# A change to a kernel

A Trainium2 kernel in raw Bass for eight cores. Each change is traced through the code before it is run; then its result is given, and at the end why.

## The inputs

From the reference program:

~~~python
kernel_name = 'mk_recurrent_d1_jaxref_1024_8ab2b6'
def setup_inputs(seed: int = 0):
    np.random.seed(seed)
    _w = jnp.asarray
    def _L0_attn_setup():
        import jax, jax.numpy as jnp
        import numpy as np
        D_MODEL = 1024
        NUM_HEADS = 16
        D_K = D_MODEL // NUM_HEADS
        ROPE_THETA = 10000.0
        def _apply_rope(t):
            S, dk = (t.shape[-2], t.shape[-1])
            inv_freq = 1.0 / ROPE_THETA ** (jnp.arange(0, dk, 2) / dk)
            angles = jnp.outer(jnp.arange(S), inv_freq)
            cos = jnp.repeat(jnp.cos(angles), 2, axis=-1).astype(t.dtype)
            sin = jnp.repeat(jnp.sin(angles), 2, axis=-1).astype(t.dtype)
            t_even = t[..., 0::2]
            t_odd = t[..., 1::2]
            t_rot = jnp.stack([-t_odd, t_even], axis=-1).reshape(t.shape)
            return t * cos + t_rot * sin
        key = jax.random.key(seed)
        kx, kq, kk, kv, ko = jax.random.split(key, 5)
        B, S = (4, 2048)
        std = (2.0 / (D_MODEL + D_MODEL)) ** 0.5
        def w(k):
            return jax.random.truncated_normal(k, -3.0, 3.0, (D_MODEL, D_MODEL), jnp.float32) * std
        return {'x': jax.random.normal(kx, (B, S, D_MODEL), jnp.float32), 'Wq': w(kq), 'Wk': w(kk), 'Wv': w(kv), 'Wo': w(ko)}
    _L0_attn_in = _L0_attn_setup()
    def _L0_ffn_setup():
        import jax, jax.numpy as jnp
        import numpy as np
        B, S, H, F, G = (8, 2048, 1024, 4096, 128)
        EPS = 1e-05
        def _dequant(q, scales, g):
            K, N = q.shape
            w = (q.astype(jnp.float32) - 128.0).reshape(K // g, g, N) * scales[:, None, :]
            return w.reshape(K, N)
        key = jax.random.key(seed)
        ks = jax.random.split(key, 8)
        x = jax.random.normal(ks[0], (B, S, H), dtype=jnp.float32)
        ln_gamma = jnp.ones((H,), jnp.float32)
        ln_beta = jnp.zeros((H,), jnp.float32)
        fc1_q = jax.random.randint(ks[1], (H, F), 0, 256, dtype=jnp.int32)
        fc2_q = jax.random.randint(ks[2], (F, H), 0, 256, dtype=jnp.int32)
        fc1_scales = jax.random.uniform(ks[3], (H // G, F), jnp.float32) * 0.02 + 0.001
        fc2_scales = jax.random.uniform(ks[4], (F // G, H), jnp.float32) * 0.02 + 0.001
        fc1_bias = jax.random.normal(ks[5], (F,), jnp.float32) * 0.02
        fc2_bias = jax.random.normal(ks[6], (H,), jnp.float32) * 0.02
        return {'x': x, 'ln_gamma': ln_gamma, 'ln_beta': ln_beta, 'fc1_q': fc1_q, 'fc1_scales': fc1_scales, 'fc1_bias': fc1_bias, 'fc2_q': fc2_q, 'fc2_scales': fc2_scales, 'fc2_bias': fc2_bias}
    _L0_ffn_in = _L0_ffn_setup()
    _d = {
        "L0_attn_x": _L0_attn_in["x"],
        "L0_attn_Wq": _L0_attn_in["Wq"],
        "L0_attn_Wk": _L0_attn_in["Wk"],
        "L0_attn_Wv": _L0_attn_in["Wv"],
        "L0_attn_Wo": _L0_attn_in["Wo"],
        "L0_ffn_ln_gamma": _L0_ffn_in["ln_gamma"],
        "L0_ffn_ln_beta": _L0_ffn_in["ln_beta"],
        "L0_ffn_fc1_q": _L0_ffn_in["fc1_q"],
        "L0_ffn_fc1_scales": _L0_ffn_in["fc1_scales"],
        "L0_ffn_fc1_bias": _L0_ffn_in["fc1_bias"],
        "L0_ffn_fc2_q": _L0_ffn_in["fc2_q"],
        "L0_ffn_fc2_scales": _L0_ffn_in["fc2_scales"],
        "L0_ffn_fc2_bias": _L0_ffn_in["fc2_bias"],
    }
    _x0 = _d["L0_attn_x"]
    _d["L0_attn_x"] = jax.random.normal(jax.random.fold_in(jax.random.key(seed), 1), (8, 2048, 1024), dtype=_x0.dtype)
    del _x0
    return _d
~~~

## The kernel

This version passes the check below. Parts that the changes do not touch are left out, as marked.

~~~python
import numpy as np
from contextlib import ExitStack
import concourse.bass as bass
import concourse.mybir as mybir
from concourse.bass_utils import run_bass_kernel_spmd
F32 = mybir.dt.float32
BF16 = mybir.dt.bfloat16
I32 = mybir.dt.int32
AF = mybir.ActivationFunctionType
ALU = mybir.AluOpType
AX = mybir.AxisListType
S = 2048
D = 1024
H = 16
DK = 64
F = 4096
NT = S // 128
NCH = D // 128
NFC = F // 128
NP = H // 2
EPS = 1e-5
LN8 = float(np.log(0.125))
BASE = 16896
TOP = 229344
def fap(t, dims, offset=0):
    return bass.AP(t, offset, [[t.shape[1], 128]] + [list(d) for d in dims])
LEAD = 40.0
LAST_FILL = 147
N_ATT = 48
class Waits:
    def __init__(self, e):
        self.e = e
        self.past = {}
    def wait_ge(self, sem, value):
        if self.past.get(sem.num, 0) < value:
            self.past[sem.num] = value
            self.e.wait_ge(sem, value)
    def at(self, ins, sem, value):
        if self.past.get(sem.num, 0) < value:
            self.past[sem.num] = value
            ins._wait_ge(sem, value)
        return ins
class Plan:
    def __init__(self):
        self.steps = [(m, qg, c) for m in range(NP) for qg in range(4) for c in range(2 * qg + 2)]
        self.front_late()
        self.make_order()
        self.make_steps()
    def front_late(self):
        late = []
        self.front = []
# ... lines 52 to 75 left out
        at = 0.0
        for what, m, part in blocks:
# ... lines 78 to 91 left out
        at = 0.0
# ... lines 93 to 102 left out
    def weight(self, m, qg, c):
        w = 1.8 if c == 2 * qg + 1 else 3.0 if c == 2 * qg else 3.2
        w += 5.5 if c == 0 else 0.5 if c == 1 else 0.0
        return 1.15 * w if m == 0 else w
    def make_steps(self):
        ns = len(self.steps)
        self.fill = {s: [] for s in range(-1, ns)}
        self.due = {s: [] for s in range(ns + 8)}
        self.dq = {}
        self.use = {}
# ... lines 113 to 124 left out
        def begin(key, b):
            self.bank[key] = b
            self.prior[key] = newest[b]
        def end(key, s):
            self.use[key] = len(self.use)
            self.step_of[key] = s
            newest[self.bank[key]] = self.use[key]
        def place(piece, s):
# ... lines 133 to 136 left out
            if piece[0] in "qv":
# ... lines 138 to 149 left out
                self.sq_read[(m, j, tg)] = sq_use
                if m == NP - 1:
                    if j == 1:
                        self.due[s + 3].append(("rope7", tg, 0))
                elif tg == 3:
                    sin = s + (4 if m == 5 else 5)
                    add = max(sin + 2, 20 * (m - 1))
                    self.due[sin].append(("sin", m, j))
                    self.due[sin + 1].append(("cos", m, j))
# ... lines 159 to 162 left out
            if piece[0] == "norm7" or (piece[0] == "norm" and piece != ("norm", 0, 1)):
                sq_use = self.use[piece]
        def fill_to(target, s):
            nonlocal filled
            while pieces and filled + 0.5 * pieces[0][0] <= target:
                cost, piece = pieces.pop(0)
                filled += cost
                place(piece, s)
        fill_to(LEAD, -1)
        done = 0
# ... lines 173 to 187 left out
def build_nc():
    nc = bass.Bass("TRN2", target_bir_lowering=False)
    nc.sbuf_base = TOP
    x_d = nc.dram_tensor("x", [S, D], F32, kind="ExternalInput")
    wq_d = nc.dram_tensor("wq", [NP * 128, D], F32, kind="ExternalInput")
    wk_d = nc.dram_tensor("wk", [NP * 128, D], F32, kind="ExternalInput")
    wv_d = nc.dram_tensor("wv", [D, D], F32, kind="ExternalInput")
    wo_d = nc.dram_tensor("wo", [D, D], F32, kind="ExternalInput")
    gam_d = nc.dram_tensor("ln_gamma", [128, NCH], F32, kind="ExternalInput")
    bet_d = nc.dram_tensor("ln_beta", [128, NCH], F32, kind="ExternalInput")
    q1_d = nc.dram_tensor("fc1_q", [NFC * 128, D], I32, kind="ExternalInput")
    s1_d = nc.dram_tensor("fc1_scales", [NFC, D], F32, kind="ExternalInput")
    b1_d = nc.dram_tensor("fc1_bias", [128, NFC], F32, kind="ExternalInput")
    q2_d = nc.dram_tensor("fc2_q", [F, D], I32, kind="ExternalInput")
    s2_d = nc.dram_tensor("fc2_scales", [NFC, D], F32, kind="ExternalInput")
    b2_d = nc.dram_tensor("fc2_bias", [D], F32, kind="ExternalInput")
    ang_d = nc.dram_tensor("angles", [96, S], F32, kind="ExternalInput")
    idn_d = nc.dram_tensor("ident", [128, 128], F32, kind="ExternalInput")
    msk_d = nc.dram_tensor("cmask", [128, 128], F32, kind="ExternalInput")
    out_d = nc.dram_tensor("out", [S, D], F32, kind="ExternalOutput")
    y_d = nc.dram_tensor("y_spill", [8 * 128, NFC * 256], BF16, kind="Internal")
    w1_d = nc.dram_tensor("w1_deq", [NFC * 128, D], BF16, kind="Internal")
    w2_d = nc.dram_tensor("w2_deq", [F, D], BF16, kind="Internal")
    g2_d = nc.dram_tensor("g2_row", [16, 128], F32, kind="Internal")
    def at(name, cols, dt, off):
        return nc.alloc_sbuf_tensor_at(name, [128, cols], dt, offset=off).ap().tensor
    pos = [BASE]
    def const(name, cols, dt, size):
        off = pos[0]
        pos[0] += (cols * size + 31) // 32 * 32
        return at(name, cols, dt, off)
# ... lines 219 to 244 left out
    def region(size):
        off = pos[0]
        pos[0] += size
        assert pos[0] <= TOP, pos[0]
        return off
    RA, RB, RC = region(32768), region(32768), region(32768)
    RD = region(16384)
    RE = region(20480)
    RF = region(12288)
    RG = region(18432)
    RH = region(8192)
    RI = region(8192)
    RK = region(20480)
# ... lines 258 to 260 left out
    qb = [[at(f"qk{i}{j}", S, BF16, RD + 8192 * i + 4096 * j) for j in range(2)] for i in range(2)]
    raw = [at(f"raw{j}", S, BF16, RE + 4096 * j) for j in range(2)]
    swp = [at(f"swp{j}", S, BF16, RE + 8192 + 4096 * j) for j in range(2)]
    sq = at("sq", S, BF16, RE + 16384)
    pbuf = [at(f"pb{i}", 1024, BF16, RF + 2048 * i) for i in range(6)]
    linv = [at(f"linv{i}", 512, F32, RG + 2048 * i) for i in range(2)]
    wqk = [[at(f"wqk{i}{j}", 1024, BF16, RH + 4096 * i + 2048 * j) for j in range(2)] for i in range(2)]
    cos_t = at("cos_t", S, BF16, RI)
    sin_t = at("sin_t", S, BF16, RI + 4096)
# ... lines 270 to 278 left out
    ang = at("ang_sb", S, F32, RG)
    wave = at("wave_sb", S, BF16, RG + 8192)
# ... lines 281 to 290 left out
    plan = Plan()
    steps = plan.steps
    ns = len(steps)
    n_kt = 2 * ns
    def use(*key):
        return plan.use[key] + 1
    n_use = len(plan.use)
    def last_v(p):
        return use("v", p, 7)
    def bound_no(m, tg=0):
        return m if m < NP - 1 else NP - 1 + tg
    def dq_set(k):
        return k % 3 if k < N_ATT else k % 2
    def dq_loaded(k):
        return 32 * (k // 3 + 1 if k < N_ATT else N_ATT // 3 + 1 + (k - N_ATT) // 2)
    n_jobs = 2 * NFC
    with ExitStack() as es:
        def sem(name):
            return es.enter_context(nc.semaphore(name))
        def sems(name, n):
            return [sem(f"{name}{i}") for i in range(n)]
        ps = [es.enter_context(nc.psum_tensor(f"ps{i}", [128, 1024], F32)) for i in range(4)]
        fb = [ps[3][:, 0:512], ps[3][:, 512:1024]]
        ring = [ps[i][:, 512 * j:512 * (j + 1)] for i in (0, 1) for j in (0, 1)]
        d_x, d_idn, d_msk, d_const, d_ang, d_wave = sems("d_x", 8), sem("d_idn"), sem("d_msk"), sem("d_const"), sem("d_ang"), sem("d_wave")
        d_wqk, d_wv, d_swp, d_swp0, d_swp7 = sems("d_wqk", 2), sems("d_wv", 4), sems("d_swp", 2), sems("d_swp0", 4), sems("d_swp7", 4)
        d_dqin, d_dqout, d_g2row, d_g2rep = sems("d_dqin", 3), sems("d_dqout", 3), sem("d_g2row"), sem("d_g2rep")
        d_w1, d_w2, d_wo, d_yout, d_y = sems("d_w1", 4), sem("d_w2"), sem("d_wo"), sems("d_yout", 3), sems("d_y", 3)
        d_xt, d_out = sems("d_xt", 2), sems("d_out", 2)
        s_set = sem("s_set")
        s_bn, s_ag, s_lnv, s_r1, s_nb, s_xnb, s_T, s_xn = (sem(n) for n in ("s_bn", "s_ag", "s_lnv", "s_r1", "s_nb", "s_xnb", "s_T", "s_xn"))
        s_sin, s_qk0, s_raw0, s_v0, s_v0out, s_sq0, s_cos0, s_rope0 = (sem(n) for n in ("s_sin", "s_qk0", "s_raw0", "s_v0", "s_v0out", "s_sq0", "s_cos0", "s_rope0"))
        s_use, s_evac, s_sq, s_cos, s_rope, s_sq7, s_cos7, s_rope7 = (sem(n) for n in ("s_use", "s_evac", "s_sq", "s_cos", "s_rope", "s_sq7", "s_cos7", "s_rope7"))
        s_run, s_bprod, s_bln, s_bexp, s_stb, s_g2p, s_g2e = (sem(n) for n in ("s_run", "s_bprod", "s_bln", "s_bexp", "s_stb", "s_g2p", "s_g2e"))
        s_sc, s_exp, s_mask, s_val, s_lns, s_li, s_o = (sem(n) for n in ("s_sc", "s_exp", "s_mask", "s_val", "s_lns", "s_li", "s_o"))
        s_dq, s_hg, s_h, s_fc1, s_silu = (sem(n) for n in ("s_dq", "s_hg", "s_h", "s_fc1", "s_silu"))
        s_op, s_fc2, s_res, s_z, s_gate, s_gs, s_fin = (sem(n) for n in ("s_op", "s_fc2", "s_res", "s_z", "s_gate", "s_gs", "s_fin"))
        def sync_prog(e):
            w = Waits(e)
            def load_x(t):
                if t >= 5:
                    w.wait_ge(s_xnb, t - 4)
                e.dma_start(out=xbuf[t % 8][:], in_=x_d[128 * t:128 * (t + 1), :]).then_inc(d_x[t % 8], 16)
            def dq_load(k):
# ... lines 335 to 337 left out
                if k < 3:
                    w.wait_ge(s_xnb, NT)
                    w.wait_ge(s_T, NT)
                    w.wait_ge(d_wave, 128)
                elif k < N_ATT:
                    w.wait_ge(s_dq, k - 2)
                else:
# ... lines 345 to 347 left out
            def dq_store(k):
                wt, c = divmod(k, NFC)
                w.wait_ge(s_dq, k + 1)
                e.dma_start(out=(w1_d, w2_d)[wt][128 * c:128 * (c + 1), :], in_=dqo[dq_set(k)][:]).then_inc(d_dqout[dq_set(k)], 16)
            def load_w1(f):
                w.wait_ge(*((s_use, use("q", NP - 1, 1, 3)) if f < 4 else (s_fc1, 4 * (f - 3))))
                if f < 3:
                    for k in (NFC - 1, NFC - 2, NFC - 3):
                        w.wait_ge(d_dqout[dq_set(k)], 16 * (k // 3 + 1))
                e.dma_start(out=w1t[f % 4][:], in_=w1_d[128 * f:128 * (f + 1), :]).then_inc(d_w1[f % 4], 16)
            def wait_stored():
                for k in (N_ATT - 1, N_ATT - 2, N_ATT - 3):
                    w.wait_ge(d_dqout[dq_set(k)], 16 * (k // 3 + 1))
            def load_y(g):
                if g == 0:
                    w.wait_ge(s_dq, n_jobs)
                    w.wait_ge(d_yout[(NFC - 4) % 3], 16 * ((NFC - 4) // 3 + 1))
                    e.dma_start(out=ybuf[0][:, 0:256 * (NFC - 3)], in_=y_d[0:128, 0:256 * (NFC - 3)]).then_inc(d_y[0], 16)
                    return
                w.wait_ge(*((s_fc1, 4 * NFC) if g < 3 else (s_fc2, 4 * (g - 2))))
                for f in (NFC - 1, NFC - 2, NFC - 3):
                    w.wait_ge(d_yout[f % 3], 16 * (f // 3 + 1))
                e.dma_start(out=ybuf[g % 3][:], in_=y_d[128 * g:128 * (g + 1), :]).then_inc(d_y[g % 3], 16)
            def load_xt(t):
                if t >= 2:
                    w.wait_ge(s_fin, 2 * t - 2)
                w.wait_ge(s_h, NCH)
                w.wait_ge(s_rope7, 4)
                e.dma_start(out=xt[t % 2][:], in_=x_d[128 * t:128 * (t + 1), :]).then_inc(d_xt[t % 2], 16)
            for t in range(5):
                load_x(t)
            e.dma_start(out=ang[0:96, :], in_=ang_d[:]).then_inc(d_ang, 16)
            for t in range(1, NT):
                if t + 4 < NT:
                    load_x(t + 4)
# ... lines 383 to 386 left out
            for s in range(ns):
# ... lines 388 to 395 left out
                if ("g2",) in plan.fill[s]:
                    w.wait_ge(s_evac, use("g2"))
                    e.dma_start(out=g2_d[:], in_=g2b[0:16, :]).then_inc(d_g2row, 16)
                if s == ns - 4:
# ... lines 400 to 433 left out
        def gpsimd_prog(e):
# ... lines 435 to 444 left out
            e.memset(hsel[64:128, 1:2], 1.0).then_inc(s_set, 1)
            def load_wqk(m):
                e.dma_start(out=wqk[m % 2][0][:], in_=wq_d[128 * m:128 * (m + 1), :]).then_inc(d_wqk[m % 2], 16)
                e.dma_start(out=wqk[m % 2][1][:], in_=wk_d[128 * m:128 * (m + 1), :]).then_inc(d_wqk[m % 2], 16)
            def load_wv(p):
                e.dma_start(out=fap(wv[p], [[256, NCH], [1, 256]]),
                            in_=bass.AP(wv_d, 256 * p, [[D, 128], [128 * D, NCH], [1, 256]])).then_inc(d_wv[p], 16)
            def exchange(j, lo, hi, done):
                for a, b in ((0, 32), (32, 0), (64, 96), (96, 64)):
                    e.dma_start(out=swp[j][a:a + 32, lo:hi], in_=raw[j][b:b + 32, lo:hi]).then_inc(done, 16)
            def exchange0(j, tg):
                w.wait_ge(s_raw0, 2 * tg + j + 1)
                exchange(j, 512 * tg, 512 * (tg + 1), d_swp0[tg])
            load_wqk(0)
            load_wv(0)
            for t in range(NT + 3):
# ... lines 461 to 463 left out
                    load_wqk(1)
                if t == 6:
                    w.wait_ge(s_sin, 1)
                    for r in range(0, 128, 32):
                        k = 32 if r % 64 == 0 else 64
                        e.dma_start(out=cos_t[r:r + 32, :], in_=wave[0:32, :]).then_inc(d_wave, 16)
                        e.dma_start(out=sin_t[r:r + 32, :], in_=wave[k:k + 32, :]).then_inc(d_wave, 16)
                for what, a, b in plan.front[t]:
                    if what == "raw":
                        exchange0(a, b)
            exchange0(0, 3)
            exchange0(1, 3)
            for s in range(-1, ns):
                if s in (3, 5, 7):
                    w.wait_ge(s_sc, 2 * s)
                    if s == 3:
                        w.wait_ge(s_qk0, 8)
                        load_wqk(2)
                    else:
                        load_wv(2 if s == 5 else 3)
                for piece in plan.fill[s]:
                    if piece[0] != "q" or piece[4] < NCH - 1:
                        continue
                    _, m, j, tg, _ = piece
                    if m == NP - 1:
                        w.wait_ge(s_evac, use("q", m, j, tg))
                        w.wait_ge(s_rope, 2 * (NP - 3) + j + 1)
                        exchange(j, 512 * tg, 512 * (tg + 1), d_swp7[tg])
                    elif tg == 3:
                        w.wait_ge(s_evac, use("q", m, j, 3))
                        if m > 1:
                            w.wait_ge(s_rope, 2 * (m - 2) + j + 1)
                        else:
                            w.wait_ge(s_rope0, 4)
                        exchange(j, 0, S, d_swp[j])
                        if j == 1 and m + 2 < NP:
                            w.wait_ge(s_use, use("q", m, 1, 3))
                            load_wqk(m + 2)
                if s == 100:
                    w.wait_ge(d_g2row, 16)
                    e.dma_start(out=g2_rep[:], in_=bass.AP(g2_d, 0, [[0, 128], [1, S]])).then_inc(d_g2rep, 16)
# ... lines 505 to 511 left out
        def scalar_prog(e):
            w = Waits(e)
            def stats(t):
                w.wait_ge(s_set, 1)
                w.at(e.activation(lnv[:, t:t + 1], mv[:, 2 * t + 1:2 * t + 2], AF.Ln, bias=eps[:, 0:1]),
                     s_ag, t + 1).then_inc(s_lnv, 1)
                w.at(e.activation(r1[:, t:t + 1], lnv[:, t:t + 1], AF.Exp, scale=-0.5), s_lnv, t + 1).then_inc(s_r1, 1)
            def norm(t):
                if t >= 2:
                    w.wait_ge(s_T, t - 1)
                w.at(e.activation(xnb[t % 2][:], xbuf[t % 8][:], AF.Identity, bias=nb[:, t:t + 1],
                                  scale=r1[:, t:t + 1]), s_nb, t + 1).then_inc(s_xnb, 1)
            def to_xn(t):
                w.at(e.activation(fap(xn, [[S, NCH], [1, 128]], offset=128 * t),
                                  fb[t % 2].bitcast(BF16).rearrange("p (a b) -> p a b", b=128), AF.Copy),
                     s_T, t + 1).then_inc(s_xn, 1)
            for t in range(NT + 2):
# ... lines 529 to 533 left out
                    to_xn(t - 2)
                if t == 6:
                    w.wait_ge(d_ang, 16)
                    e.activation(wave[0:96, :], ang[0:96, :], AF.Sin).then_inc(s_sin, 1)
            w.wait_ge(s_g2p, 2)
            e.activation(lnv[:], g2t[:], AF.Ln, bias=eps[:, 0:1]).then_inc(s_g2e, 1)
            w.wait_ge(s_g2e, 1)
            e.activation(g2t[:], lnv[:], AF.Exp, scale=-0.5).then_inc(s_g2e, 1)
            def bound(r):
                w.wait_ge(s_set, 2)
                w.at(e.activation(nm2[0:1, 3:4], nm2[0:1, 2:3], AF.Ln), s_bprod, r + 1).then_inc(s_bln, 1)
                w.at(e.activation(nm2[0:1, 2:3], nm2[0:1, 3:4], AF.Exp, scale=0.5, bias=ln8[0:1, 0:1]),
                     s_bln, r + 1).then_inc(s_bexp, 1)
            def probs(s, i):
                m, qg, c = steps[s]
                n_done = 2 * s + i
                kt = 2 * c + i
                off = max(0, 128 * (kt - 4 * qg))
                n = 512 - off
                w.wait_ge(s_evac, use("spread7", qg) if m == NP - 1 else use("spread", m))
                bias = negub7[:, qg:qg + 1] if m == NP - 1 else negub[:, m:m + 1]
                w.at(e.activation(fap(pbuf[n_done % 6], [[512, 2], [1, n]], offset=off),
                                  fap(ps[i], [[512, 2], [1, n]], offset=off), AF.Exp, bias=bias, scale=0.125),
                     s_sc, n_done + 1).then_inc(s_exp, 1)
            def inverse_sums(s):
                m, qg, c = steps[s]
                if c < 2 * qg + 1:
                    return
                g = 4 * m + qg
                if g >= 2:
                    w.wait_ge(s_o, g - 1)
                w.at(e.activation(linv[g % 2][:], ps[2][:, 512:1024], AF.Ln), s_val, s + 1).then_inc(s_lns, 1)
                w.at(e.activation(linv[g % 2][:], linv[g % 2][:], AF.Exp, scale=-1.0), s_lns, g + 1).then_inc(s_li, 1)
# ... lines 567 to 590 left out
        def vector_prog(e):
            w = Waits(e)
            def stats(t):
                o = 12 * (t % 2)
                w.at(e.bn_stats(bst[:, o:o + 6], xbuf[t % 8][:, 0:512]), d_x[t % 8], 16 * (t // 8 + 1))
                e.bn_stats(bst[:, o + 6:o + 12], xbuf[t % 8][:, 512:1024]).then_inc(s_bn, 1)
                w.at(e.bn_aggr(mv[:, 2 * t:2 * t + 2], bst[:, o:o + 12]), s_bn, t + 1).then_inc(s_ag, 1)
            def norm(t):
                w.at(e.tensor_scalar(nb[:, t:t + 1], mv[:, 2 * t:2 * t + 1], r1[:, t:t + 1], -1.0, ALU.mult, ALU.mult),
                     s_r1, t + 1).then_inc(s_nb, 1)
            def raw0(j, tg):
                w.at(e.tensor_copy(raw[j][:, 512 * tg:512 * (tg + 1)], ps[2][:, 512 * j:512 * (j + 1)]),
                     s_qk0, 2 * tg + j + 1).then_inc(s_raw0, 1)
            def v0_out(t2):
                w.at(e.tensor_copy(fap(v_tm, [[D, 2], [1, 256]], offset=2 * D * t2),
                                   ps[t2 % 2][:, 0:512].rearrange("p (a b) -> p a b", b=256)),
                     s_v0, t2 + 1).then_inc(s_v0out, 1)
            def square0(tg):
                lo, hi = 512 * tg, 512 * (tg + 1)
                w.at(e.tensor_mul(sq[:, lo:hi], raw[0][:, lo:hi], raw[0][:, lo:hi]), s_raw0, 2 * tg + 2).then_inc(s_sq0, 1)
                e.tensor_mul(sqb[:, lo:hi], raw[1][:, lo:hi], raw[1][:, lo:hi]).then_inc(s_sq0, 1)
            def products(lo, hi, target, s_prod, n, s_sum):
                for j in range(2):
                    e.tensor_mul(swp[j][:, lo:hi], swp[j][:, lo:hi], sin_t[:, lo:hi])
                    e.tensor_mul(raw[j][:, lo:hi], raw[j][:, lo:hi], cos_t[:, lo:hi]).then_inc(s_prod, 1)
                w.at(e.tensor_add(target[0][:, lo:hi], raw[0][:, lo:hi], swp[0][:, lo:hi]), s_prod, 2 * n + 1)
                w.at(e.tensor_add(target[1][:, lo:hi], raw[1][:, lo:hi], swp[1][:, lo:hi]), s_prod, 2 * n + 2).then_inc(s_sum, 1)
            def rope0(tg):
                w.wait_ge(d_swp0[tg], 128)
                w.wait_ge(d_wave, 128)
                products(512 * tg, 512 * (tg + 1), qb[0], s_cos0, tg, s_rope0)
            for t in range(NT + 3):
                if t < NT:
                    stats(t)
# ... lines 625 to 646 left out
            def dequantize(k, out):
                i = dq_set(k)
                w.wait_ge(s_xnb, NT)
                w.wait_ge(s_T, NT)
                w.wait_ge(d_wave, 128)
                if 3 <= k < N_ATT:
                    w.wait_ge(d_dqout[i], 16 * (k // 3))
                w.at(e.scalar_tensor_tensor(out, dqi[i][:], -128.0, dqs[i][:], ALU.add, ALU.mult),
                     d_dqin[i], dq_loaded(k)).then_inc(s_dq, 1)
            def unit_out(m, j, tg):
                n = use("q", m, j, tg)
                lo, hi = 512 * tg, 512 * (tg + 1)
                if m > 1:
                    w.wait_ge(s_rope, 2 * (m - 2) + j + 1)
                else:
                    w.wait_ge(s_rope0, tg + 1)
                w.at(e.tensor_copy(raw[j][:, lo:hi], fb[plan.bank["q", m, j, tg]]), s_use, n).then_inc(s_evac, 1)
                if m < NP - 1 and tg < 3:
                    return
                if plan.sq_read[m, j, tg] is not None:
                    w.wait_ge(s_use, plan.sq_read[m, j, tg] + 1)
                if m == NP - 1:
                    w.at(e.tensor_mul(sq[:, 512 * j:512 * (j + 1)], raw[j][:, lo:hi], raw[j][:, lo:hi]),
                         s_evac, n).then_inc(s_sq7, 1)
                else:
                    w.at(e.tensor_mul(sq[:], raw[j][:], raw[j][:]), s_evac, n).then_inc(s_sq, 1)
            def v_out(p, t2):
                w.at(e.tensor_copy(fap(v_tm, [[D, 2], [1, 256]], offset=2 * D * t2 + 256 * p),
                                   fb[plan.bank["v", p, t2]].rearrange("p (a b) -> p a b", b=256)),
                     s_use, use("v", p, t2)).then_inc(s_evac, 1)
            def norm_out(m, j):
                if j == 0 and m > 0:
                    w.wait_ge(s_use, use("rows", m - 1))
                w.at(e.reduce_max(nm[:, j:j + 1], fb[plan.bank["norm", m, j]], axis=AX.X),
                     s_use, use("norm", m, j)).then_inc(s_evac, 1)
            def norm7_out(tg):
                b = plan.bank["norm7", tg]
                w.at(e.reduce_max(nm7[0:64, tg:tg + 1], ps[3][0:64, 512 * b:512 * (b + 1)], axis=AX.X),
                     s_use, use("norm7", tg)).then_inc(s_evac, 1)
            def bound(r, pair):
                e.tensor_scalar(nm2[0:1, 2:3], pair[:, 0:1], pair[:, 1:2], 1e-18, ALU.mult, ALU.max).then_inc(s_bprod, 1)
                w.at(e.tensor_scalar(stb[0:1, 0:1], nm2[0:1, 2:3], 1.0, -1.0, ALU.add, ALU.mult),
                     s_bexp, r + 1).then_inc(s_stb, 1)
            def rows_out(m):
                n = use("rows", m)
                b = plan.bank["rows", m]
                w.at(e.reduce_max(nm2[0:1, 0:2], ps[3][0:1, 512 * b:512 * b + 256].rearrange("p (a b) -> p a b", b=128),
                                  axis=AX.X), s_use, n).then_inc(s_evac, 1)
                w.wait_ge(s_evac, n)
                bound(m, nm2[0:1, 0:2])
            def rows7_out(tg):
                n = use("rows7", tg)
                b = plan.bank["rows7", tg]
                w.at(e.reduce_max(run7[0:1, 0:2] if tg == 0 else run7[0:1, 2:4],
                                  ps[3][0:1, 512 * b:512 * b + 64].rearrange("p (a b) -> p a b", b=32),
                                  axis=AX.X), s_use, n).then_inc(s_evac, 1)
                w.wait_ge(s_evac, n)
                if tg > 0:
                    e.tensor_max(run7[0:1, 0:2], run7[0:1, 0:2], run7[0:1, 2:4]).then_inc(s_run, 1)
                    w.wait_ge(s_run, tg)
                bound(NP - 1 + tg, run7[0:1, 0:2])
            def spread_out(key, dst):
                w.at(e.tensor_copy(dst, fb[plan.bank[key]][:, 0:1]), s_use, use(*key)).then_inc(s_evac, 1)
            def g2_out():
                w.wait_ge(s_use, use("g2"))
                b = plan.bank["g2",]
                e.tensor_copy(g2b[0:16, :], ps[3][0:16, 512 * b:512 * b + 128]).then_inc(s_evac, 1)
            def filler(piece):
                kind = piece[0]
# ... lines 716 to 731 left out
                elif kind == "g2":
                    g2_out()
            def rope_sin(m, j):
                w.wait_ge(d_wave, 128)
                w.at(e.tensor_mul(swp[j][:], swp[j][:], sin_t[:]), d_swp[j], 64 * m)
            def rope_cos(m, j):
                e.tensor_mul(raw[j][:], raw[j][:], cos_t[:]).then_inc(s_cos, 1)
            def rope_add(m, j):
                if m >= 2:
                    w.wait_ge(s_sc, 40 * (m - 1))
                w.at(e.tensor_add(qb[m % 2][j][:], raw[j][:], swp[j][:]), s_cos, 2 * (m - 1) + j + 1).then_inc(s_rope, 1)
            def rope7(tg):
                w.wait_ge(d_swp7[tg], 128)
                w.wait_ge(s_sc, 40 * (NP - 2))
                products(512 * tg, 512 * (tg + 1), qb[(NP - 1) % 2], s_cos7, tg, s_rope7)
            def gain(fc):
                w.wait_ge(d_g2rep, 16)
                w.wait_ge(s_use, use("q", NP - 1, 1, 3))
                e.tensor_mul(xn[:, S * fc:S * (fc + 1)], xn[:, S * fc:S * (fc + 1)], g2_rep[:]).then_inc(s_hg, 1)
            def shift(fc):
                w.at(e.tensor_scalar(xn[:, S * fc:S * (fc + 1)], xn[:, S * fc:S * (fc + 1)], gam[:, fc:fc + 1],
                                     bet[:, fc:fc + 1], ALU.mult, ALU.add), s_hg, fc + 1).then_inc(s_h, 1)
            def masks(s):
                m, qg, c = steps[s]
                for kt in (2 * c, 2 * c + 1):
                    off = 128 * (kt - 4 * qg)
                    if off < 0:
                        continue
                    p = pbuf[(2 * s + kt - 2 * c) % 6]
                    diag = fap(p, [[512, 2], [1, 128]], offset=off)
                    w.wait_ge(d_msk, 16)
                    w.at(e.tensor_mul(diag, diag, fap(msk, [[0, 2], [1, 128]])), s_exp, 2 * s + kt - 2 * c + 1).then_inc(s_mask, 1)
            def scale(s):
                m, qg, c = steps[s]
                if c < 2 * qg + 1:
                    return
                g = 4 * m + qg
                w.wait_ge(s_xnb, NT)
                if m == 4:
                    w.wait_ge(s_v0, 8)
                elif m > 4:
                    w.wait_ge(s_use, last_v(m - 4))
                w.at(e.tensor_mul(o_fm[:, S * m + 512 * qg:S * m + 512 * (qg + 1)], ps[2][:, 0:512], linv[g % 2][:]),
                     s_li, g + 1).then_inc(s_o, 1)
# ... lines 776 to 806 left out
            for t in range(NT):
# ... lines 808 to 818 left out
                for hf in range(2):
# ... lines 820 to 822 left out
                    w.at(e.scalar_tensor_tensor(ff[:, lo:hi], z[:, lo:hi], 0.5, ff[:, lo:hi], ALU.mult, ALU.add),
                         s_fc2, n).then_inc(s_z, 1)
                    w.at(e.tensor_mul(ff[:, lo:hi], ff[:, lo:hi], sp[:, lo:hi]), s_gate, n).then_inc(s_gs, 1)
                    w.at(e.tensor_add(ff[:, lo:hi], ff[:, lo:hi], xx[:, lo:hi]), s_gs, n).then_inc(s_fin, 1)
        def tensor_prog(e):
            w = Waits(e)
            def transposes(t):
                pt = fb[t % 2].bitcast(BF16)
                w.wait_ge(d_idn, 16)
                if t >= 2:
                    w.wait_ge(s_xn, t - 1)
                for fc in range(NCH):
                    last = w.at(e.transpose(pt[:, 128 * fc:128 * (fc + 1)], xnb[t % 2][:, 128 * fc:128 * (fc + 1)], idn[:]),
                                s_xnb, t + 1)
                last.then_inc(s_T, 1)
            def qk0(j, tg):
                p = ps[2][:, 512 * j:512 * (j + 1)]
                w.wait_ge(d_wqk[0], 32)
                w.wait_ge(s_xn, 4 * tg + 4)
                if tg >= 1:
                    w.wait_ge(s_raw0, 2 * (tg - 1) + j + 1)
                for fc in range(NCH):
                    last = e.matmul(p, wqk[0][j][:, 128 * fc:128 * (fc + 1)], xn[:, S * fc + 512 * tg:S * fc + 512 * (tg + 1)],
                                    start=(fc == 0), stop=(fc == NCH - 1))
                last.then_inc(s_qk0, 1)
            def v_piece(z, p, t, u, fc, free):
                for r in (0, 64):
                    last = e.matmul(z[r:r + 64, 256 * u:256 * (u + 1)], xn[:, S * fc + 128 * t + r:S * fc + 128 * t + r + 64],
                                    wv[p][:, 256 * fc:256 * (fc + 1)], start=(fc == 0), stop=(fc == NCH - 1),
                                    tile_position=(0, r), skip_group_check=True)
                    if (u, fc) == (0, 0):
                        free(last)
                return last
            def v0(t2):
                w.wait_ge(d_wv[0], 16)
                w.wait_ge(s_xn, 2 * t2 + 2)
                for u in range(2):
                    for fc in range(NCH):
                        last = v_piece(ps[t2 % 2][:, 0:512], 0, 2 * t2 + u, u, fc, lambda ins: w.at(ins, s_v0out, t2 - 1))
                last.then_inc(s_v0, 1)
# ... lines 863 to 875 left out
            def bank_free(key, ins):
                if plan.prior[key] is None:
                    return w.at(ins, s_xn, NT - 1 + plan.bank[key])
                return w.at(ins, s_evac, plan.prior[key] + 1)
# ... lines 880 to 893 left out
            def v_unit(p, t2, u, fc):
                key = ("v", p, t2)
                if (u, fc) == (0, 0):
                    w.wait_ge(d_wv[p], 16)
                    w.wait_ge(s_xn, 2 * t2 + 2)
                last = v_piece(fb[plan.bank[key]], p, 2 * t2 + u, u, fc, lambda ins: bank_free(key, ins))
                if (u, fc) == (1, NCH - 1):
                    last.then_inc(s_use, 1)
# ... lines 902 to 915 left out
            def rows(m):
                key = ("rows", m)
                b = plan.bank[key]
                w.wait_ge(s_evac, use("norm", m, 0))
                w.wait_ge(s_evac, use("norm", m, 1))
                w.wait_ge(d_const, 80)
                bank_free(key, e.transpose(ps[3][0:1, 512 * b:512 * b + 128], nm[:, 0:1], idn_f[:]))
                e.transpose(ps[3][0:1, 512 * b + 128:512 * b + 256], nm[:, 1:2], idn_f[:]).then_inc(s_use, 1)
            def spread(key, r):
                w.wait_ge(s_stb, r + 1)
                bank_free(key, e.matmul(fb[plan.bank[key]][:, 0:1], ones_row[0:1, :], stb[0:1, 0:1], start=True,
                                        stop=True)).then_inc(s_use, 1)
            def norms7(tg):
                key = ("norm7", tg)
                b = plan.bank[key]
                w.wait_ge(s_sq7, 2 * tg + 2)
                for j in range(2):
                    last = e.matmul(ps[3][32 * j:32 * (j + 1), 512 * b:512 * (b + 1)], hsel[:], sq[:, 512 * j:512 * (j + 1)],
                                    start=True, stop=True, tile_position=(0, 32 * j), skip_group_check=True)
                    bank_free(key, last)
                last.then_inc(s_use, 1)
            def rows7(tg):
                key = ("rows7", tg)
                b = plan.bank[key]
                w.wait_ge(s_evac, use("norm7", tg))
                bank_free(key, e.transpose(ps[3][0:1, 512 * b:512 * b + 64], nm7[0:64, tg:tg + 1],
                                           idn_f[0:64, 0:64])).then_inc(s_use, 1)
            def g2_rows():
                key = ("g2",)
                b = plan.bank[key]
                w.wait_ge(s_g2e, 2)
                w.wait_ge(d_const, 80)
                bank_free(key, e.transpose(ps[3][0:16, 512 * b:512 * b + 128], g2t[:, 0:16], idn_f[:])).then_inc(s_use, 1)
# ... lines 949 to 988 left out
            def values(s):
                m, qg, c = steps[s]
                g = 4 * m + qg
                K = 4 * qg + 4
                p = m // 2
                w.wait_ge(*((s_v0out, c + 1) if p == 0 else (s_evac, use("v", p, c))))
                for what in range(2):
                    for i in range(2):
# ... lines 997 to 999 left out
                        if kt == 0 and g > 0:
                            w.wait_ge((s_o, s_lns)[what], g)
                        for jj in range(2):
                            v_at = 1024 * kt + 64 * (2 * m + jj)
# ... lines 1004 to 1051 left out
            def fc2(t):
# ... lines 1053 to 1057 left out
                if t >= 2:
                    w.wait_ge(s_z, 2 * (t - 1))
                w.wait_ge(s_evac, n_use)
                for hf in range(2):
                    lo, hi = 512 * hf, 512 * (hf + 1)
# ... lines 1063 to 1083 left out
_CONST_CACHE = {}
def _constants():
# ... lines 1086 to 1089 left out
    ang = np.outer(inv_freq, np.arange(S, dtype=np.float64))
    def wrap(a):
        a = (a + np.pi) % (2 * np.pi) - np.pi
        return np.clip(a, -3.1415925, 3.1415925).astype(np.float32)
    s = wrap(ang)
    _CONST_CACHE.update(
        angles=np.concatenate([wrap(ang + np.pi / 2), -s, s], axis=0),
        ident=np.eye(128, dtype=np.float32),
        cmask=(np.arange(128)[:, None] <= np.arange(128)[None, :]).astype(np.float32),
        wperm=np.array([64 * h + 2 * k + par for h in range(H) for par in range(2) for k in range(32)]),
    )
    return _CONST_CACHE
def kernel(L0_attn_x, L0_attn_Wq, L0_attn_Wk, L0_attn_Wv, L0_attn_Wo,
           L0_ffn_ln_gamma, L0_ffn_ln_beta, L0_ffn_fc1_q, L0_ffn_fc1_scales,
           L0_ffn_fc1_bias, L0_ffn_fc2_q, L0_ffn_fc2_scales, L0_ffn_fc2_bias):
    c = _constants()
    x = np.ascontiguousarray(np.asarray(L0_attn_x, dtype=np.float32))
    def pairs(w):
        w = np.asarray(w, np.float32)[:, c["wperm"]].reshape(NCH, 128, NP, 128)
        return np.ascontiguousarray(w.transpose(2, 1, 0, 3).reshape(NP * 128, D))
    q1 = np.asarray(L0_ffn_fc1_q, np.int32).reshape(NCH, 128, NFC, 128)
    s1 = np.asarray(L0_ffn_fc1_scales, np.float32).reshape(NCH, NFC, 128)
    shared = {
        "wq": pairs(L0_attn_Wq),
        "wk": pairs(L0_attn_Wk),
        "wv": np.ascontiguousarray(np.asarray(L0_attn_Wv, np.float32)),
        "wo": np.ascontiguousarray(np.asarray(L0_attn_Wo, np.float32)),
        "ln_gamma": np.ascontiguousarray(np.asarray(L0_ffn_ln_gamma, np.float32).reshape(NCH, 128).T),
        "ln_beta": np.ascontiguousarray(np.asarray(L0_ffn_ln_beta, np.float32).reshape(NCH, 128).T),
        "fc1_q": np.ascontiguousarray(q1.transpose(2, 1, 0, 3).reshape(NFC * 128, D)),
        "fc1_scales": np.ascontiguousarray(s1.transpose(1, 0, 2).reshape(NFC, D)),
        "fc1_bias": np.ascontiguousarray(np.asarray(L0_ffn_fc1_bias, np.float32).reshape(NFC, 128).T),
        "fc2_q": np.ascontiguousarray(np.asarray(L0_ffn_fc2_q, np.int32)),
        "fc2_scales": np.ascontiguousarray(np.asarray(L0_ffn_fc2_scales, np.float32)),
        "fc2_bias": np.ascontiguousarray(np.asarray(L0_ffn_fc2_bias, np.float32)),
        "angles": c["angles"], "ident": c["ident"], "cmask": c["cmask"],
    }
    in_maps = [dict(shared, x=np.ascontiguousarray(x[b])) for b in range(8)]
    nc = build_nc()
    res = run_bass_kernel_spmd(nc, in_maps, core_ids=list(range(8)))
    return np.stack([res.results[b]["out"] for b in range(8)], axis=0)
~~~

## The check

Each version is built for the chip and then run in the instruction-level simulator with its race detector on. The run must end, and the outputs must be finite and agree with the reference within bounds. A version can fail by a data race, a semaphore race, a deadlock, NaN or inf, wrong values, a read of memory that it has not written, or a refusal by the build. The simulator fills memory that was never written with NaN and refuses most reads of bytes that still belong to an earlier tile.

## Change 1, to the kernel above

~~~diff
--- before.py
+++ after.py
@@ -20,6 +20,7 @@
 NP = H // 2
 EPS = 1e-5
 LN8 = float(np.log(0.125))
+SWAP = [i ^ 16 for i in range(32)]
 BASE = 16896
 TOP = 229344
 def fap(t, dims, offset=0):
@@ -150,9 +151,9 @@
                 self.sq_read[(m, j, tg)] = sq_use
                 if m == NP - 1:
                     if j == 1:
-                        self.due[s + 3].append(("rope7", tg, 0))
+                        self.due[s + 2].append(("rope7", tg, 0))
                 elif tg == 3:
-                    sin = s + (4 if m == 5 else 5)
+                    sin = s + 2
                     add = max(sin + 2, 20 * (m - 1))
                     self.due[sin].append(("sin", m, j))
                     self.due[sin + 1].append(("cos", m, j))
@@ -201,7 +202,7 @@
     q2_d = nc.dram_tensor("fc2_q", [F, D], I32, kind="ExternalInput")
     s2_d = nc.dram_tensor("fc2_scales", [NFC, D], F32, kind="ExternalInput")
     b2_d = nc.dram_tensor("fc2_bias", [D], F32, kind="ExternalInput")
-    ang_d = nc.dram_tensor("angles", [96, S], F32, kind="ExternalInput")
+    ang_d = nc.dram_tensor("angles", [128, S], F32, kind="ExternalInput")
     idn_d = nc.dram_tensor("ident", [128, 128], F32, kind="ExternalInput")
     msk_d = nc.dram_tensor("cmask", [128, 128], F32, kind="ExternalInput")
     out_d = nc.dram_tensor("out", [S, D], F32, kind="ExternalOutput")
@@ -313,13 +314,13 @@
         fb = [ps[3][:, 0:512], ps[3][:, 512:1024]]
         ring = [ps[i][:, 512 * j:512 * (j + 1)] for i in (0, 1) for j in (0, 1)]
         d_x, d_idn, d_msk, d_const, d_ang, d_wave = sems("d_x", 8), sem("d_idn"), sem("d_msk"), sem("d_const"), sem("d_ang"), sem("d_wave")
-        d_wqk, d_wv, d_swp, d_swp0, d_swp7 = sems("d_wqk", 2), sems("d_wv", 4), sems("d_swp", 2), sems("d_swp0", 4), sems("d_swp7", 4)
+        d_wqk, d_wv = sems("d_wqk", 2), sems("d_wv", 4)
         d_dqin, d_dqout, d_g2row, d_g2rep = sems("d_dqin", 3), sems("d_dqout", 3), sem("d_g2row"), sem("d_g2rep")
         d_w1, d_w2, d_wo, d_yout, d_y = sems("d_w1", 4), sem("d_w2"), sem("d_wo"), sems("d_yout", 3), sems("d_y", 3)
         d_xt, d_out = sems("d_xt", 2), sems("d_out", 2)
         s_set = sem("s_set")
         s_bn, s_ag, s_lnv, s_r1, s_nb, s_xnb, s_T, s_xn = (sem(n) for n in ("s_bn", "s_ag", "s_lnv", "s_r1", "s_nb", "s_xnb", "s_T", "s_xn"))
-        s_sin, s_qk0, s_raw0, s_v0, s_v0out, s_sq0, s_cos0, s_rope0 = (sem(n) for n in ("s_sin", "s_qk0", "s_raw0", "s_v0", "s_v0out", "s_sq0", "s_cos0", "s_rope0"))
+        s_sin, s_swp0, s_swp, s_swp7, s_qk0, s_raw0, s_v0, s_v0out, s_sq0, s_cos0, s_rope0 = (sem(n) for n in ("s_sin", "s_swp0", "s_swp", "s_swp7", "s_qk0", "s_raw0", "s_v0", "s_v0out", "s_sq0", "s_cos0", "s_rope0"))
         s_use, s_evac, s_sq, s_cos, s_rope, s_sq7, s_cos7, s_rope7 = (sem(n) for n in ("s_use", "s_evac", "s_sq", "s_cos", "s_rope", "s_sq7", "s_cos7", "s_rope7"))
         s_run, s_bprod, s_bln, s_bexp, s_stb, s_g2p, s_g2e = (sem(n) for n in ("s_run", "s_bprod", "s_bln", "s_bexp", "s_stb", "s_g2p", "s_g2e"))
         s_sc, s_exp, s_mask, s_val, s_lns, s_li, s_o = (sem(n) for n in ("s_sc", "s_exp", "s_mask", "s_val", "s_lns", "s_li", "s_o"))
@@ -338,7 +339,7 @@
                 if k < 3:
                     w.wait_ge(s_xnb, NT)
                     w.wait_ge(s_T, NT)
-                    w.wait_ge(d_wave, 128)
+                    w.wait_ge(d_wave, 64)
                 elif k < N_ATT:
                     w.wait_ge(s_dq, k - 2)
                 else:
@@ -376,7 +377,7 @@
                 e.dma_start(out=xt[t % 2][:], in_=x_d[128 * t:128 * (t + 1), :]).then_inc(d_xt[t % 2], 16)
             for t in range(5):
                 load_x(t)
-            e.dma_start(out=ang[0:96, :], in_=ang_d[:]).then_inc(d_ang, 16)
+            e.dma_start(out=ang[:], in_=ang_d[:]).then_inc(d_ang, 16)
             for t in range(1, NT):
                 if t + 4 < NT:
                     load_x(t + 4)
@@ -449,12 +450,6 @@
             def load_wv(p):
                 e.dma_start(out=fap(wv[p], [[256, NCH], [1, 256]]),
                             in_=bass.AP(wv_d, 256 * p, [[D, 128], [128 * D, NCH], [1, 256]])).then_inc(d_wv[p], 16)
-            def exchange(j, lo, hi, done):
-                for a, b in ((0, 32), (32, 0), (64, 96), (96, 64)):
-                    e.dma_start(out=swp[j][a:a + 32, lo:hi], in_=raw[j][b:b + 32, lo:hi]).then_inc(done, 16)
-            def exchange0(j, tg):
-                w.wait_ge(s_raw0, 2 * tg + j + 1)
-                exchange(j, 512 * tg, 512 * (tg + 1), d_swp0[tg])
             load_wqk(0)
             load_wv(0)
             for t in range(NT + 3):
@@ -464,15 +459,9 @@
                     load_wqk(1)
                 if t == 6:
                     w.wait_ge(s_sin, 1)
-                    for r in range(0, 128, 32):
-                        k = 32 if r % 64 == 0 else 64
-                        e.dma_start(out=cos_t[r:r + 32, :], in_=wave[0:32, :]).then_inc(d_wave, 16)
-                        e.dma_start(out=sin_t[r:r + 32, :], in_=wave[k:k + 32, :]).then_inc(d_wave, 16)
-                for what, a, b in plan.front[t]:
-                    if what == "raw":
-                        exchange0(a, b)
-            exchange0(0, 3)
-            exchange0(1, 3)
+                    for r in (0, 64):
+                        e.dma_start(out=cos_t[r:r + 64, :], in_=wave[0:64, :]).then_inc(d_wave, 16)
+                        e.dma_start(out=sin_t[r:r + 64, :], in_=wave[64:128, :]).then_inc(d_wave, 16)
             for s in range(-1, ns):
                 if s in (3, 5, 7):
                     w.wait_ge(s_sc, 2 * s)
@@ -485,20 +474,9 @@
                     if piece[0] != "q" or piece[4] < NCH - 1:
                         continue
                     _, m, j, tg, _ = piece
-                    if m == NP - 1:
-                        w.wait_ge(s_evac, use("q", m, j, tg))
-                        w.wait_ge(s_rope, 2 * (NP - 3) + j + 1)
-                        exchange(j, 512 * tg, 512 * (tg + 1), d_swp7[tg])
-                    elif tg == 3:
-                        w.wait_ge(s_evac, use("q", m, j, 3))
-                        if m > 1:
-                            w.wait_ge(s_rope, 2 * (m - 2) + j + 1)
-                        else:
-                            w.wait_ge(s_rope0, 4)
-                        exchange(j, 0, S, d_swp[j])
-                        if j == 1 and m + 2 < NP:
-                            w.wait_ge(s_use, use("q", m, 1, 3))
-                            load_wqk(m + 2)
+                    if tg == 3 and j == 1 and m + 2 < NP:
+                        w.wait_ge(s_use, use("q", m, 1, 3))
+                        load_wqk(m + 2)
                 if s == 100:
                     w.wait_ge(d_g2row, 16)
                     e.dma_start(out=g2_rep[:], in_=bass.AP(g2_d, 0, [[0, 128], [1, S]])).then_inc(d_g2rep, 16)
@@ -534,7 +512,7 @@
                     to_xn(t - 2)
                 if t == 6:
                     w.wait_ge(d_ang, 16)
-                    e.activation(wave[0:96, :], ang[0:96, :], AF.Sin).then_inc(s_sin, 1)
+                    e.activation(wave[:], ang[:], AF.Sin).then_inc(s_sin, 1)
             w.wait_ge(s_g2p, 2)
             e.activation(lnv[:], g2t[:], AF.Ln, bias=eps[:, 0:1]).then_inc(s_g2e, 1)
             w.wait_ge(s_g2e, 1)
@@ -609,16 +587,18 @@
                 lo, hi = 512 * tg, 512 * (tg + 1)
                 w.at(e.tensor_mul(sq[:, lo:hi], raw[0][:, lo:hi], raw[0][:, lo:hi]), s_raw0, 2 * tg + 2).then_inc(s_sq0, 1)
                 e.tensor_mul(sqb[:, lo:hi], raw[1][:, lo:hi], raw[1][:, lo:hi]).then_inc(s_sq0, 1)
-            def products(lo, hi, target, s_prod, n, s_sum):
+            def products(lo, hi, target, s_turn, s_prod, n, s_sum):
                 for j in range(2):
-                    e.tensor_mul(swp[j][:, lo:hi], swp[j][:, lo:hi], sin_t[:, lo:hi])
+                    e.stream_shuffle(swp[j][:, lo:hi].bitcast(F32), raw[j][:, lo:hi].bitcast(F32), SWAP).then_inc(s_turn, 1)
+                for j in range(2):
+                    w.at(e.tensor_mul(swp[j][:, lo:hi], swp[j][:, lo:hi], sin_t[:, lo:hi]), s_turn, 2 * n + j + 1)
                     e.tensor_mul(raw[j][:, lo:hi], raw[j][:, lo:hi], cos_t[:, lo:hi]).then_inc(s_prod, 1)
                 w.at(e.tensor_add(target[0][:, lo:hi], raw[0][:, lo:hi], swp[0][:, lo:hi]), s_prod, 2 * n + 1)
                 w.at(e.tensor_add(target[1][:, lo:hi], raw[1][:, lo:hi], swp[1][:, lo:hi]), s_prod, 2 * n + 2).then_inc(s_sum, 1)
             def rope0(tg):
-                w.wait_ge(d_swp0[tg], 128)
-                w.wait_ge(d_wave, 128)
-                products(512 * tg, 512 * (tg + 1), qb[0], s_cos0, tg, s_rope0)
+                w.wait_ge(s_raw0, 2 * tg + 2)
+                w.wait_ge(d_wave, 64)
+                products(512 * tg, 512 * (tg + 1), qb[0], s_swp0, s_cos0, tg, s_rope0)
             for t in range(NT + 3):
                 if t < NT:
                     stats(t)
@@ -648,7 +628,7 @@
                 i = dq_set(k)
                 w.wait_ge(s_xnb, NT)
                 w.wait_ge(s_T, NT)
-                w.wait_ge(d_wave, 128)
+                w.wait_ge(d_wave, 64)
                 if 3 <= k < N_ATT:
                     w.wait_ge(d_dqout[i], 16 * (k // 3))
                 w.at(e.scalar_tensor_tensor(out, dqi[i][:], -128.0, dqs[i][:], ALU.add, ALU.mult),
@@ -732,8 +712,13 @@
                 elif kind == "g2":
                     g2_out()
             def rope_sin(m, j):
-                w.wait_ge(d_wave, 128)
-                w.at(e.tensor_mul(swp[j][:], swp[j][:], sin_t[:]), d_swp[j], 64 * m)
+                w.wait_ge(d_wave, 64)
+                if m > 1:
+                    w.wait_ge(s_rope, 2 * (m - 2) + j + 1)
+                else:
+                    w.wait_ge(s_rope0, 4)
+                w.at(e.stream_shuffle(swp[j][:].bitcast(F32), raw[j][:].bitcast(F32), SWAP), s_evac, use("q", m, j, 3)).then_inc(s_swp, 1)
+                w.at(e.tensor_mul(swp[j][:], swp[j][:], sin_t[:]), s_swp, 2 * (m - 1) + j + 1)
             def rope_cos(m, j):
                 e.tensor_mul(raw[j][:], raw[j][:], cos_t[:]).then_inc(s_cos, 1)
             def rope_add(m, j):
@@ -741,9 +726,10 @@
                     w.wait_ge(s_sc, 40 * (m - 1))
                 w.at(e.tensor_add(qb[m % 2][j][:], raw[j][:], swp[j][:]), s_cos, 2 * (m - 1) + j + 1).then_inc(s_rope, 1)
             def rope7(tg):
-                w.wait_ge(d_swp7[tg], 128)
+                w.wait_ge(s_evac, use("q", NP - 1, 1, tg))
+                w.wait_ge(s_rope, 2 * (NP - 2))
                 w.wait_ge(s_sc, 40 * (NP - 2))
-                products(512 * tg, 512 * (tg + 1), qb[(NP - 1) % 2], s_cos7, tg, s_rope7)
+                products(512 * tg, 512 * (tg + 1), qb[(NP - 1) % 2], s_swp7, s_cos7, tg, s_rope7)
             def gain(fc):
                 w.wait_ge(d_g2rep, 16)
                 w.wait_ge(s_use, use("q", NP - 1, 1, 3))
@@ -1092,11 +1078,12 @@
         a = (a + np.pi) % (2 * np.pi) - np.pi
         return np.clip(a, -3.1415925, 3.1415925).astype(np.float32)
     s = wrap(ang)
+    c = wrap(ang + np.pi / 2)
     _CONST_CACHE.update(
-        angles=np.concatenate([wrap(ang + np.pi / 2), -s, s], axis=0),
+        angles=np.concatenate([c[:16], c[:16], c[16:], c[16:], -s[:16], s[:16], -s[16:], s[16:]], axis=0),
         ident=np.eye(128, dtype=np.float32),
         cmask=(np.arange(128)[:, None] <= np.arange(128)[None, :]).astype(np.float32),
-        wperm=np.array([64 * h + 2 * k + par for h in range(H) for par in range(2) for k in range(32)]),
+        wperm=np.array([64 * h + 2 * k + par for h in range(H) for b in range(2) for par in range(2) for k in range(16 * b, 16 * b + 16)]),
     )
     return _CONST_CACHE
 def kernel(L0_attn_x, L0_attn_Wq, L0_attn_Wk, L0_attn_Wv, L0_attn_Wo,
~~~

### Trace

1. Hunks in order.
- `SWAP = [i ^ 16 for i in range(32)]`: a new 32-entry partition mask.
- `place`: rope7 moves from s+3 to s+2; sin moves from s+4/5 to s+2; `add` keeps its formula.
- `ang_d` grows from [96, S] to [128, S].
- Semaphores: `d_swp`, `d_swp0`, `d_swp7` go (10 of them); `s_swp0`, `s_swp`, `s_swp7` come.
- `d_wave` target falls from 128 to 64 in `dq_load`, `dequantize`, `rope0` and `rope_sin`.
- Sync loads all 128 rows of `ang`; the Sin covers all 128 rows of `wave`.
- Gpsimd loses `exchange` and `exchange0` with their waits; the tables now go out in 64-row blocks.
- Vector: `products`, `rope0`, `rope_sin`, `rope7` build `swp` with `stream_shuffle`.
- `_constants`: new `angles` order and new `wperm`.

2. Does the maths still match? New `wperm` per head: b=0 gives even k 0..15 on rows 0..15 and odd k 0..15 on rows 16..31; b=1 gives k 16..31 on rows 32..63 in the same way. `i ^ 16` sends row 0 to 16 and back inside each 32-row quadrant, so each even element meets its odd partner. `angles` rows 0..63 are c[:16], c[:16], c[16:], c[16:], the cosines of those rows. Rows 64..127 are -s[:16], s[:16], -s[16:], s[16:]. Even output is e·cos − o·sin and odd is o·cos + e·sin, which is the rotation. Q and K go through the same `pairs`, the 64-row head blocks that `hsel` and the scores use are intact, and V and Wo are not permuted. Values agree.

3. Table bytes and counts. For r in (0, 64), two DMAs each: 4 × 16 = 64, so `w.wait_ge(d_wave, 64)` is the full count, which the DMA page requires before all data has landed. `cos_t` gets rows 0..63 and 64..127 from `wave[0:64]`; `sin_t` gets both halves from `wave[64:128]`. The Sin writes all 128 rows and waits `d_ang` 16, after `ang[:]` is loaded from [128, S]; 8 × 16 = 128 rows concatenate. `ang` and `wave` were already 128-partition allocations, so no byte offset moves. No row is read unwritten.

4. Is `stream_shuffle` legal here? Both operands are SBUF, full partitions, start quadrant 0, a 32-entry mask. The Trainium skill's VectorE page lists STREAM_SHUFFLE and a 32-way permute, in fp32 as in bf16. `raw[j][:, lo:hi].bitcast(F32)` turns 512 bf16 into 256 fp32; lo is a multiple of 512, so the start is 4-byte aligned, and both buffers start on 4096-byte steps. `bitcast` on a sliced view already serves in `fb[t % 2].bitcast(BF16)`. A pair seen as fp32 has its exponent from the upper bf16, so it is NaN only if that bf16 is NaN or inf. If the path flushed subnormals, only a pair whose upper value is essentially zero would lose its partner, which is tiny in effect. Nothing here refuses the operand.

5. `products`, first trip (rope0, n=0): shuffle 0 raises `s_swp0` to 1, shuffle 1 to 2. The sin multiply waits 1 for j=0, and only then does the in-place cosine multiply overwrite `raw[0]`; j=1 waits 2 in the same way. Middle n=1 waits 3 and 4; last n=3 waits 7 and 8. Both shuffle outputs and the reads of unrotated `raw` are therefore complete before each overwrite. The input is covered by `w.wait_ge(s_raw0, 2 * tg + 2)`, both copies of that tg. Could `swp` still be in use? Each rope0 tg owns its own 512 columns, so no earlier reader exists.

6. `rope_sin` for m=1: waits `s_rope0` 4, all adds that read `swp` from pair 0, and `s_evac` at `use("q", 1, j, 3)`, the last of the four raw copies. The shuffle raises `s_swp` to 1 (j=0), and the multiply waits 2·0+0+1 = 1; j=1 gives 2. At m=6, j=1 the target is 12, the twelfth shuffle. For m>1 the wait `s_rope` ≥ 2(m−2)+j+1 is exactly add (m−1, j), the previous reader of `swp[j]`. `rope_cos` comes one due slot later and follows the sin multiply, whose wait proved the shuffle finished reading `raw[j]`. Ordered.

7. `rope7`: `s_rope` ≥ 2·6 = 12 covers adds (6,0) and (6,1), the last readers of whole `swp`. `s_evac` at (7,1,tg) covers the j=1 copy and, when j=0 is used earlier, the j=0 copy. `s_swp7` counts as in step 5 with n=tg. The following `xt` load still waits `s_rope7` 4, after all `raw` and `swp` use.

8. Can the earlier due slots deadlock the vector queue? Sin for (m, j) waits add (m−1, j); `unit_out(m, j, 0)` already waits on that same add and precedes, so the add is ahead in the queue. Add remains at `max(sin + 2, 20 * (m - 1))`, hence not before the scores it needs by more than before. Its order after cos (sin+1) holds. Two questions remain: whether the evacuation of a piece in fill[s] comes before due[s+2] on vector, and whether rope7's wait `s_sc` 240 (steps through 119) is reachable one step earlier. The vector step loop and the pair-7 placement are left out. Sin moved from s+4/5 and rope7 by one step only; the printed lines show no cycle.

9. Gpsimd neighbours of the removed block. `load_wqk(m + 2)` keeps `s_use` at (m,1,3), the last PE reader of that weight slot; `m + 2 < NP` excludes m=7 and 6. Does `load_wv` at s=5, 7 lose an order that the exchanges gave? It still waits `s_sc` 10 or 14; scores that far need the probability steps, which need the pair-0 bound over all 2048 columns and so all raw copies. `g2_rep` keeps `d_g2row`. The addresses of `wv` and `g2_rep` are left out, so aliasing beyond this is not decided here.

10. Removed names: no printed line still mentions `d_swp`, `d_swp0`, `d_swp7` or `exchange`, and `products` has both callers updated to seven arguments. The new local `c` in `_constants` is an array used only there.

11. Weighing: no fault follows from the printed lines. The riskiest new access is the full-width shuffle overwriting `swp[j]` while reading `raw[j]`; the `s_rope`/`s_rope0` waits and the `s_evac` wait in `rope_sin` close it, and `s_swp` closes the read after it. The residual risk is a deadlock from the two earlier due slots. The forecast is a pass.

Verdict before the run: it passes the check (chance of passing: 80 in 100).

### Result

The version passed the check. It also gave the right result on a Trainium2 chip.

## Why change 1 passed

A near version read memory that it had not written, or went out of bounds:

~~~text
RuntimeError: Attempt to read data for sbuf tensor rawf0_80 (id: 43) accessed memory that's potentially conflicting with
  - raw0_76 (line 214, 
~~~

From that version to this one:

~~~diff
--- before.py
+++ after.py
@@ -263,6 +263,4 @@
     raw = [at(f"raw{j}", S, BF16, RE + 4096 * j) for j in range(2)]
     swp = [at(f"swp{j}", S, BF16, RE + 8192 + 4096 * j) for j in range(2)]
-    rawf = [at(f"rawf{j}", S // 2, F32, RE + 4096 * j) for j in range(2)]
-    swpf = [at(f"swpf{j}", S // 2, F32, RE + 8192 + 4096 * j) for j in range(2)]
     sq = at("sq", S, BF16, RE + 16384)
     pbuf = [at(f"pb{i}", 1024, BF16, RF + 2048 * i) for i in range(6)]
@@ -592,5 +590,5 @@
             def products(lo, hi, target, s_turn, s_prod, n, s_sum):
                 for j in range(2):
-                    e.stream_shuffle(swpf[j][:, lo // 2:hi // 2], rawf[j][:, lo // 2:hi // 2], SWAP).then_inc(s_turn, 1)
+                    e.stream_shuffle(swp[j][:, lo:hi].bitcast(F32), raw[j][:, lo:hi].bitcast(F32), SWAP).then_inc(s_turn, 1)
                 for j in range(2):
                     w.at(e.tensor_mul(swp[j][:, lo:hi], swp[j][:, lo:hi], sin_t[:, lo:hi]), s_turn, 2 * n + j + 1)
@@ -720,5 +718,5 @@
                 else:
                     w.wait_ge(s_rope0, 4)
-                w.at(e.stream_shuffle(swpf[j][:], rawf[j][:], SWAP), s_evac, use("q", m, j, 3)).then_inc(s_swp, 1)
+                w.at(e.stream_shuffle(swp[j][:].bitcast(F32), raw[j][:].bitcast(F32), SWAP), s_evac, use("q", m, j, 3)).then_inc(s_swp, 1)
                 w.at(e.tensor_mul(swp[j][:], swp[j][:], sin_t[:]), s_swp, 2 * (m - 1) + j + 1)
             def rope_cos(m, j):
~~~

The riskiest place is the new `stream_shuffle`, which moves pairs of bf16 as one fp32 through `swp[j]` and `raw[j]`. This version takes the fp32 view from the tensor that was written: `raw[j][:, lo:hi].bitcast(F32)`. The vector copies in `raw0` and `unit_out` write those bytes under the name `raw`, so the shuffle reads a tensor whose writes are known.

The near version declared a second tensor, `rawf`, at the same offset `RE + 4096 * j`, and shuffled `rawf[j]`. The message names the pair: a read of `rawf0` conflicts with `raw0`. The rule comes from the message: the simulator refuses most reads of bytes written under one SBUF tensor's name through another tensor laid over them. `swpf` had the same shape of fault, since the sin multiply reads `swp[j]`; that part was not run, because the read of `rawf0` stopped first.

Order also holds. In `rope_sin` the shuffle waits for `use("q", m, j, 3)` on `s_evac` and for the earlier add on `s_rope` or `s_rope0`. The multiply waits for `s_swp` at `2 * (m - 1) + j + 1`. In `products` each multiply waits for its shuffle at `2 * n + j + 1`, before the cosine overwrites `raw[j]`. The version also gave the right result on a chip.

The trace in hindsight. The forecast was right. Steps 4 to 7 decided it: a bitcast of the same tensor, then the counts on `s_turn`, `s_swp`, `s_rope` and `s_evac`, which recount correctly.

Step 8 is false in "`unit_out(m, j, 0)` already waits on that same add" for m = 1: there it waits `s_rope0` at tg + 1 = 1, while the new sin waits 4. For m > 1 the words hold.

Step 8 also rested on the left-out vector step loop, and step 9 on left-out addresses of `wv` and `g2_rep`. The pass settles that the earlier due slots cause no deadlock in the simulator or on the chip run. Step 4 never weighed the choice of `bitcast` against a second tensor over the same bytes.

To carry over. When a change reads existing SBUF bytes at another dtype, check that the view is a bitcast of the tensor that was written, not a second tensor allocated at the same offset.
